# A change to a kernel

A Trainium2 kernel in raw Bass. Each change is traced through the code before it is run; then its result is given, and at the end why.

## The inputs

From the reference program:

~~~python
kernel_name = 'mk_conv_seq_d2_conv_nchw512_r2_df1198'
~~~

The reference program's inputs, by name, type and shape:

~~~text
x: float32 [4, 256, 32, 32]
L0_conv_wq: float32 [256, 256]
L0_conv_wk: float32 [256, 256]
L0_conv_wv: float32 [256, 256]
L0_conv_dw_kernel: float32 [768, 1, 5, 5]
L0_conv_pw_kernel: float32 [768, 8, 1, 1]
L0_conv_proj_kernel: float32 [256, 512, 1, 1]
L0_conv_bn_gamma: float32 [256]
L0_conv_bn_beta: float32 [256]
L0_conv_bn_mean: float32 [256]
L0_conv_bn_var: float32 [256]
L1_conv_f_w: float32 [256, 256]
L1_conv_f_b: float32 [256]
L1_conv_g_w: float32 [256, 256]
L1_conv_g_b: float32 [256]
L1_conv_h_w: float32 [256, 256]
L1_conv_h_b: float32 [256]
L1_conv_o_w: float32 [256, 256]
L1_conv_o_b: float32 [256]
~~~

## The kernel

This version passes the check below. Parts that the changes do not touch are left out, as marked.

~~~python
from contextlib import ExitStack
import numpy as np
import concourse.bass as bass
from concourse import mybir
ALU = mybir.AluOpType
ACT = mybir.ActivationFunctionType
AX = mybir.AxisListType
F32 = mybir.dt.float32
F32R = mybir.dt.float32r
P = 128
B = 4
C = 256
SIDE = 32
N = SIDE * SIDE
CK = C // P
HALF = N // 2
NB = N // P
D = 8
HEADS = C // D
HPT = P // D
TILES = 3 * CK
TAPS = 5
PAD = TAPS // 2
ROW = SIDE + PAD
IMG = (SIDE + 2 * PAD) * ROW + PAD
IMG += -IMG % 4
KV0 = PAD * ROW
RB = -(-SIDE * ROW // P)
SCW = P + 1
# ... lines 30 to 34 left out
NTAPS = TAPS * TAPS
MIDDLE = NTAPS // 2
TAP_ORDER = [MIDDLE] + [i for i in range(NTAPS) if i not in (MIDDLE, MIDDLE + 1)] + [MIDDLE + 1]
DVE_TILES = (2, 3, 0, 1)
POOL_TILES = (4, 5)
# ... lines 40 to 46 stand in the diff
PE_SHARED_TAPS = 10
PE_TAPS = [(PE_TILE, i) for i in range(NTAPS)] + [(PE_SHARED_TILE, i) for i in range(PE_SHARED_TAPS)]
# ... lines 49 to 51 left out
def pool_order(taps):
    own = [(t, i) for i in range(NTAPS) for t in POOL_TILES]
# ... lines 54 to 59 stand in the diff
FIRST_POOL_SEQ = pool_order([tap for tap in ALL_TAPS if tap not in PE_TAPS])
DVE_SEQ = [(t, i) for t in DVE_TILES for i in range(NTAPS) if (t, i) not in POOL_SEQ + LATE_SEQ]
DVE_TAPS, PRODUCTS = len(DVE_SEQ), len(POOL_SEQ)
# ... lines 63 to 66 left out
FIRST_ADD_SEQ = [tap for tap in FIRST_POOL_SEQ if tap not in POOL_STARTS]
POOL_ADDS = len(ADD_SEQ)
# ... lines 69 to 74 stand in the diff
TAPS_Q_RAW = (0, 1)
TAPS_MAX = (2, 2, 2, 2, 2, 2, 0, 1, 0, 0)
TAPS_ATT = (0, 0, 4, 4, 2, 2, 3, 5, 2, 1)
LATES_PWKV = (2, 1, 0, 1, 0, 1, 0, 0)
LATES_RAWKV = (3, 0, 0, 1, 6, 4, 5, 1)
PRODUCTS_RAWKV = (0, 0, 0, 1, 0, 1, 0, 0)
PRODUCTS_PWQ = 2
PRODUCTS_RAWQ = (0, 0, 1, 1)
PRODUCTS_KVT = (0, 0, 1, 0, 0, 1, 1, 1, 2)
PRODUCTS_MB = 3
PRODUCTS_X1 = (2, 1, 2, 0)
# ... lines 86 to 91 stand in the diff
FIRST_TAPS = 65
FIRST_WEIGHTS = 24
FIRST_PRODUCTS_RAWKV = (0, 0, 0, 1, 2, 0, 0, 2)
FIRST_PRODUCTS_KVT = (0, 1, 0, 0, 0, 0, 0, 0, 0)
FIRST_PRODUCTS_RAWQ = (0, 0, 0, 2)
FIRST_PRODUCTS_CONV = (10, 7, 6)
FIRST_PRODUCTS_M = 18
A_BANKS = 4
# ... lines 100 to 105 stand in the diff
QUARTER = N // QUARTERS
KD_STEP = HEADS + HPT
E_PAIR, T_PAIR = 0, 2
STORES = 4
def conv_seq_kernel(nc, x, wqkv, dw, pw, proj, bn, fgw, hw, ow, l1b, masks, out):
    with ExitStack() as ctx:
        def sb(name, shape, dt=F32):
# ... lines 113 to 119 stand in the diff
        t_lo = sb("t_lo", [P, CK, N], F32R)
        raw = sb("raw", [P, TILES, IMG])
        conv = sb("conv", [P, TILES, N])
        rows = sb("rows", [P, ROW_BUFS, N])
        q_raw = sb("q_raw", [P, 2, CK, N])
        prod = sb("prod", [P, PROD_BUFS, N])
        pt = sb("pt", [P, PT_BUFS, NB, P])
        kt = sb("kt", [P, RB, C])
        vt = sb("vt", [P, RB, CK, SCW + 1])
        x1 = sb("x1", [P, CK, N])
        x1_t = sb("x1_t", [P, NB, C])
        ht = sb("ht", [P, NB, C])
        wqkv_hi = sb("wqkv_hi", [P, CK, TILES * P], F32R)
        wqkv_lo = sb("wqkv_lo", [P, CK, TILES * P], F32R)
        fg = sb("fg", [P, CK, C])
# ... lines 135 to 137 left out
        proj_sb = sb("proj_sb", [P, 2 * CK, C])
        dw_sb = sb("dw_sb", [P, TILES, NTAPS])
        oh_w = sb("oh_w", [P, CK, C])
# ... lines 141 to 147 stand in the diff
        kd = sb("kd", [P, CK * KD_STEP])
        mb = sb("mb", [P, 2 * CK, C])
        den = sb("den", [P, QUARTER])
        stats = sb("stats", [P, CK, 2, 6])
        mv = sb("mv", [P, CK, 2])
        row_c = sb("row_c", [P, NB])
        late = rows[:, CK, :]
        qp = rows[:, 0:CK, :]
        ident = mask_sb[:, 0:P]
# ... lines 157 to 159 left out
        raw_img = raw[:, :, 0:(SIDE + 2 * PAD) * ROW].rearrange("p t (y x) -> p t y x", x=ROW)
# ... lines 161 to 167 left out
        bn_ve, bn_scale, bn_shift, minus_half = (small[:, i, 0:CK] for i in range(4))
        neg_max, row_sum, row_rcp = (small[:, i, :] for i in (5, 6, 7))
# ... lines 170 to 175 stand in the diff
        acc = ps[:, 6:8, :].rearrange("p a n -> p (a n)").rearrange("p (y x) -> p y x", x=SIDE)
# ... lines 177 to 183 stand in the diff
        weights_lo = sem("weights_lo")
        constants_set = sem("constants_set")
# ... lines 186 to 196 left out
        hi_ready = sem("hi_ready")
        lo_ready = sem("lo_ready")
        a_full = sem("a_full")
        a_free = sem("a_free")
        d_full = sem("d_full")
        d_free = sem("d_free")
        den_ready = sem("den_ready")
        bc_part = sem("bc_part")
        conv_dve = sem("conv_dve")
# ... lines 206 to 210 left out
        rstd_ready = sem("rstd_ready")
        x1_ready = sem("x1_ready")
        x1_hi = sem("x1_hi")
# ... lines 214 to 219 stand in the diff
        max_ready = sem("max_ready")
        exp_done = sem("exp_done")
# ... lines 222 to 225 left out
        A_AT, D_AT = {}, {}
        def lay_out(table, units, b, at):
            for name, n in units:
# ... lines 229 to 236 stand in the diff
            nx = b_ + 1 < B
# ... lines 238 to 252 stand in the diff
            return len(FIRST_POOL_SEQ) + (PRODUCTS + LATE) * b - PRODUCTS + n
        def add_count(b, n):
# ... lines 255 to 259 left out
        def a_bank(slot):
            return ps[:, slot % A_BANKS, :]
        def d_bank(slot):
            return ps[:, 4 + slot % D_BANKS, :]
        def split_lo(engine, b):
# ... lines 265 to 271 stand in the diff
        def weight(t, i):
            return dw_sb[:, t, TAP_ORDER[i]:TAP_ORDER[i] + 1]
        def tap_view(t, i):
            dy, dx = shift(i)
# ... lines 276 to 282 stand in the diff
        def inner(image, i):
            dy, dx = shift(i)
            return image[:, max(0, -dy):SIDE - max(0, dy), max(0, -dx):SIDE - max(0, dx)]
        def square(image):
            return image.rearrange("p (y x) -> p y x", x=SIDE)
        def diagonal(t, i):
            n = PE_TAPS.index((t, i))
            for buffer in (conv[:, PE_SHARED_TILE, :], ht[:, 0:4, :].rearrange("p a c -> p (a c)"),
# ... lines 291 to 293 left out
                n -= N // P
        block = ctx.enter_context(nc.Block())
# ... lines 296 to 302 stand in the diff
            load_x(0)
            sp.dma_start(mask_sb[:], masks).then_inc(conv_loaded, 16)
            sp.dma_start(dw_sb[:], dw).then_inc(conv_loaded, 16)
            sp.dma_start(bn_sb[:], bn).then_inc(conv_loaded, 16)
            sp.dma_start(l1b_sb[:], l1b).then_inc(w_loaded, 16)
            sp.dma_start(fg_st, fgw).then_inc(w_loaded, 16)
            sp.dma_start(hw_st, hw).then_inc(w_loaded, 16)
# ... lines 310 to 325 stand in the diff
                    sp.wait_ge(d_free, D_AT["v", b] + (q + 1) * NB // STORES)
                    sp.dma_start(out[b][:, blocks, :], x1_t[:, blocks, :]).then_inc(stored, 16)
            sp.wait_ge(stored, 16 * STORES * B)
        @block.tensor
        def _(pe):
            def a_slot(slot):
                if slot >= A_BANKS:
                    pe.wait_ge(a_free, slot - A_BANKS + 1)
                return a_bank(slot)
            def d_slot(slot):
                if slot >= D_BANKS:
                    pe.wait_ge(d_free, slot - D_BANKS + 1)
                return d_bank(slot)
            def split_product(dst, terms, before_lo=lambda: None):
                for k, (lh, ll, rh, rl) in enumerate(terms):
                    pe.matmul(dst, lh, rh, start=(k == 0), stop=False)
                    pe.matmul(dst, ll, rh, start=False, stop=False)
                before_lo()
# ... lines 344 to 366 stand in the diff
                    for i in range(taps):
                        dst, view = square(bank), tap_view(t, i)
                        y0, y1 = h * SIDE // 2, (h + 1) * SIDE // 2
                        if i > 0:
                            dy, dx = shift(i)
                            y0, y1 = max(y0, -dy), min(y1, SIDE - dy)
# ... lines 373 to 378 left out
                    mm.then_inc(a_full, 1)
            def scores(slot, kv_done, blocks):
                pe.wait_ge(a_free, kv_done)
                dst = d_slot(slot)
                for h in range(CK):
                    for j in range(blocks):
                        mm = pe.matmul(dst[:, h * C:h * C + SCW], kt[:, j, h * P:(h + 1) * P],
                                       vt[:, j, h, 0:SCW], start=(j == 0), stop=(j == blocks - 1))
                mm.then_inc(d_full, 1)
# ... lines 388 to 393 left out
            def denominators(slot, scores_slot, q, q_done):
                pe.wait_ge(d_free, scores_slot + 1)
                pe.wait_ge(a_free, q_done)
                dst = d_slot(slot)
                for h in range(CK):
                    for g in range(QUARTERS):
                        mm = pe.matmul(dst[HEADS * g:HEADS * (g + 1), 0:QUARTER], kd[:, HEADS * h:HEADS * (h + 1)],
                                       q[:, h, g * QUARTER:(g + 1) * QUARTER], start=(h == 0), stop=(h == CK - 1))
                mm.then_inc(d_full, 1)
# ... lines 403 to 409 left out
            def spread_denominators(slot, dens, h):
# ... lines 411 to 422 left out
                mm.then_inc(d_full, 2)
            def energy(b, i):
                if i > 0:
                    pe.wait_ge(exp_done, NB * b + i)
# ... lines 427 to 434 left out
            def p_transposes(b, i):
                pe.wait_ge(exp_done, NB * b + i + 1)
# ... lines 437 to 442 stand in the diff
                                          ident)
                    mm.then_inc(t_full, 1)
            def values(b, i):
                pe.wait_ge(t_free, 16 * b + 2 * (i + 1))
                dst = d_slot(D_AT["v", b] + i)
                for j in range(NB):
                    mm = pe.matmul(dst[:, 0:C], pt[:, i % PT_BUFS, j, :], ht[:, j, :],
                                   start=(j == 0), stop=(j == NB - 1))
# ... lines 451 to 457 stand in the diff
                        mm = pe.matmul(dst[:, i * C:(i + 1) * C], x1[:, k, n], oh_w[:, k, :],
                                       start=(k == 0), stop=(k == CK - 1))
                mm.then_inc(d_full, 1)
            def body(b):
                with_next = b + 1 < B
                pe.wait_ge(conv_dve, dve_count(b, KV_TAPS))
                pe.wait_ge(conv_pool, add_count(b, POOL_ADDS))
                for j in range(A_PWKV):
                    dst = a_slot(A_AT["pwkv", b] + j)
                    for t in range(CK, TILES):
                        c0 = (t - CK) * P
                        mm = pe.matmul(dst[:, c0:c0 + P], conv[:, t, j * P:(j + 1) * P], pw_sb[:, t, :],
# ... lines 470 to 483 stand in the diff
                            pe.wait_ge(conv_pool, late_add_count(b, LATE - 1))
# ... lines 485 to 500 stand in the diff
                    dst = d_slot(D_AT["proj", b] + u)
# ... lines 502 to 505 left out
                    mm.then_inc(d_full, 1)
                if with_next:
                    score_transposes(A_AT["st_raw", b + 1], D_AT["sc_raw", b + 1])
                output_weights(b, 0)
# ... lines 510 to 517 stand in the diff
                    for i in range(2):
                        for k in range(CK):
# ... lines 520 to 556 stand in the diff
                    spread_denominators(D_AT["bc_raw", b + 1], 2 * b + 3, 0)
# ... lines 558 to 561 left out
                for i in range(2, NB):
                    if i == NB // 2:
                        pe.wait_ge(d_free, D_AT["t", b] + D_T)
# ... lines 565 to 567 left out
                p_transposes(b, NB - 1)
                values(b, NB - 2)
# ... lines 570 to 576 stand in the diff
                    mm = pe.matmul(ps[:, 4, m * C:(m + 1) * C], hw_st[:, k, m * P:(m + 1) * P], ow_st[:, k, :],
# ... lines 578 to 585 left out
            for m in range(CK):
                cols = slice(m * P, (m + 1) * P)
# ... lines 588 to 592 left out
            for m in range(CK):
                cols = slice(m * P, (m + 1) * P)
# ... lines 595 to 600 left out
            for k in range(CK):
# ... lines 602 to 609 stand in the diff
            diagonal_conv(A_AT["conv_shared", 0], PE_SHARED_TILE, PE_SHARED_TAPS)
# ... lines 611 to 618 left out
                body(b)
# ... lines 620 to 639 stand in the diff
                for n in range(first, min(last, len(seq))):
                    t, i = seq[n]
                    if (t, i) in POOL_STARTS:
                        act.wait_ge(a_free, image_drained(b, t))
                        if b:
                            act.wait_ge(a_full, conv_read(b - 1, t))
                        dst, part = conv[:, t, :], False
                    else:
                        m = adds.index((t, i))
                        if b:
                            act.wait_ge(conv_pool, add_count(b, max(m - PROD_BUFS + 1, 0)))
                        elif m >= PROD_BUFS:
                            act.wait_ge(conv_pool, m - PROD_BUFS + 1)
                        dst, part = prod[:, m % PROD_BUFS, :], True
                    product(dst, t, i, part)
            def product(dst, t, i, part):
# ... lines 656 to 658 left out
                act.activation(dst, view, ACT.Copy, scale=weight(t, i)).then_inc(prod_ready, 1)
            def late_products(b, first, last):
                for n in range(first, min(last, LATE)):
# ... lines 662 to 674 stand in the diff
            def fused_weights(slot, kind):
                act.wait_ge(a_full, slot + 1)
                act.copy(mb[:, CK * kind:CK * (kind + 1), :],
                         a_bank(slot).rearrange("p (h m) -> p h m", h=CK)).then_inc(a_free, 1)
            def diagonal_conv(slot, t):
                for h in range(A_CONV):
                    act.wait_ge(a_full, slot + h + 1)
                    act.copy(conv[:, t, h * HALF:(h + 1) * HALF], a_bank(slot + h)).then_inc(a_free, 1)
            def body(b):
                with_next = b + 1 < B
                done, late_done = [0], [0]
                def lates(n):
                    late_products(b, late_done[0], late_done[0] + n)
                    late_done[0] += n
                def products(n):
                    if with_next and n:
# ... lines 691 to 704 stand in the diff
                    u = A_AT["pwq", b] + i
                    act.wait_ge(a_full, u + 1)
                    act.activation(qp[:, t, h * HALF:(h + 1) * HALF], a_bank(u), ACT.Relu).then_inc(a_free, 1)
                score_transposes(A_AT["st_pw", b])
                products(PRODUCTS_PWQ)
# ... lines 710 to 718 stand in the diff
                mm.then_inc(res_biased, 1)
                fused_weights(A_AT["mb_pw", b], 1)
                products(PRODUCTS_MB)
                for u, (c, h) in enumerate(UNITS):
                    cols = slice(h * HALF, (h + 1) * HALF)
                    act.wait_ge(x1_ready, D_PROJ * b + u + 1)
                    act.copy(x1[:, c, cols], d_bank(D_AT["proj", b] + u))
                    act.activation(hi[:, c, cols], d_bank(D_AT["proj", b] + u), ACT.Copy).then_inc(x1_hi, 1)
# ... lines 727 to 732 left out
                for u in range(A_X1T):
                    s = A_AT["x1t", b] + u
                    act.wait_ge(a_full, s + 1)
# ... lines 736 to 747 stand in the diff
                    products(PRODUCTS_T[u])
                def exps(i):
                    act.wait_ge(max_ready, NB * b + i + 1)
# ... lines 751 to 755 left out
                def transposed(i):
                    if i >= PT_BUFS:
                        act.wait_ge(d_full, D_AT["v", b] + i - PT_BUFS + 1)
# ... lines 759 to 773 left out
            act.activation(wqkv_hi[:], wqkv_st, ACT.Copy).then_inc(weights_hi, 1)
            split_x(0)
            done = [0]
            def products(n):
                conv_products(0, done[0], done[0] + n)
# ... lines 779 to 791 stand in the diff
            products(FIRST_PRODUCTS_CONV[1])
# ... lines 793 to 802 left out
        def _(dve):
            steps = [0]
            def step(op):
                op.then_inc(dve_step, 1)
                steps[0] += 1
                dve.wait_ge(dve_step, steps[0])
# ... lines 809 to 842 left out
            def scores(slot):
                dve.wait_ge(d_full, slot + 1)
                src = d_bank(slot).rearrange("p (h c) -> p h c", h=CK)
                dve.tensor_tensor(s_masked[:], src[:, :, 0:P], mask_blk.unsqueeze(1).to_broadcast([P, CK, P]), ALU.mult)
                heads = kd.rearrange("p (h g) -> p h g", g=KD_STEP)[:, :, 0:HPT]
                dve.tensor_tensor(heads, mask_head.unsqueeze(1).to_broadcast([P, CK, HPT]),
                                  src[:, :, P:P + 1].to_broadcast([P, CK, HPT]), ALU.mult).then_inc(d_free, 1)
            def denominators(slot):
                dve.wait_ge(d_full, slot + 1)
                dve.tensor_scalar(den[:], d_bank(slot)[:, 0:QUARTER], ATT_EPS, None, ALU.add).then_inc(d_free, 1)
                dve.wait_ge(d_free, slot + 1)
                dve.reciprocal(den[:], den[:]).then_inc(den_ready, 1)
            def scaled_queries(slot, q, t):
                for h in range(2):
                    u = 2 * t + h
                    cols = slice(h * HALF, (h + 1) * HALF)
                    dve.wait_ge(d_full, slot + u + 1)
                    dve.tensor_tensor(q[:, t, cols], q[:, t, cols], d_bank(slot + u), ALU.mult).then_inc(d_free, 1)
            def body(b):
                with_next = b + 1 < B
                done = [0]
                def taps(n):
                    if with_next:
                        last = min(done[0] + n, DVE_TAPS - CARRY)
                        conv_taps(b + 1, done[0], last)
                        done[0] = last
# ... lines 869 to 880 left out
                for u, (c, h) in enumerate(UNITS):
                    cols = slice(h * HALF, (h + 1) * HALF)
                    bank = d_bank(D_AT["proj", b] + u)
                    dve.wait_ge(d_full, D_AT["proj", b] + u + 1)
                    dve.scalar_tensor_tensor(bank, bank, bn_scale[:, c:c + 1], x1[:, c, cols],
                                             ALU.mult, ALU.add).then_inc(x1_ready, 1)
                    taps(TAPS_PROJ[2 * u])
                    dve.wait_ge(x1_hi, D_PROJ * b + u + 1)
                    op = dve.bn_stats(stats[:, c, h, :], x1[:, c, cols])
                    if h == 1:
                        step(op)
                        step(dve.bn_aggr(mv[:, c, :], stats[:, c, :, :]))
                        dve.tensor_scalar(stat_ve[:, c:c + 1], mv[:, c, 1:2], NORM_EPS, None,
                                          ALU.add).then_inc(var_ready, 1)
# ... lines 895 to 911 stand in the diff
                for k in range(CK):
# ... lines 913 to 929 stand in the diff
                    dve.scalar_tensor_tensor(t_lo[:, c, cols], d_bank(D_AT["t", b] + u),
# ... lines 931 to 939 stand in the diff
                        dve.tensor_reduce(neg_max[:, i:i + 1], ps[:, E_PAIR:E_PAIR + 2, :].rearrange("p a n -> p (a n)"),
                                          AX.X, ALU.max, negate=True).then_inc(row_max, 1)
                        dve.wait_ge(row_max, NB * b + i + 1)
                        dve.tensor_scalar(neg_max[:, i:i + 1], neg_max[:, i:i + 1], row_c[:, i:i + 1],
                                          row_c[:, i:i + 1], ALU.subtract, ALU.add).then_inc(max_ready, 1)
# ... lines 945 to 948 left out
                    if 1 <= i <= NB:
                        dve.wait_ge(exp_done, NB * b + i)
# ... lines 951 to 991 left out
        def _(pool):
# ... lines 993 to 996 left out
            def add(total, m, i):
# ... lines 998 to 1036 left out
def kernel(x, L0_conv_wq, L0_conv_wk, L0_conv_wv, L0_conv_dw_kernel, L0_conv_pw_kernel, L0_conv_proj_kernel,
# ... lines 1038 to 1042 left out
    kind, head, d = np.meshgrid(np.arange(3), np.arange(HEADS), np.arange(D), indexing="ij")
# ... lines 1044 to 1077 left out
~~~

## The check

Each version is built for the chip and then run in the instruction-level simulator with its race detector on. The run must end, and the outputs must be finite and agree with the reference within bounds. A version can fail by a data race, a semaphore race, a deadlock, NaN or inf, wrong values, a read of memory that it has not written, or a refusal by the build. The simulator fills memory that was never written with NaN and refuses most reads of bytes that still belong to an earlier tile.

## Change 1, to the kernel above

~~~diff
--- before.py
+++ after.py
@@ -40,7 +40,7 @@
 SHARED_TILE = 1
 LATE = 10
 SHARED_TAPS = 7
-PROD_BUFS = 3
+PROD_BUFS = 5
 KV_TILES = (2, 4, 5, 3)
 Q_TILES = (0, 1)
 PE_TILE, PE_SHARED_TILE = 5, 0
@@ -54,6 +54,7 @@
     for i in range(SHARED_TAPS):
         own.insert(SHARED_AT + 2 * i, (SHARED_TILE, LATE + i))
     return [tap for tap in own if tap in taps]
+SPLIT_TILES = (SHARED_TILE,)
 LATE_SEQ = [(SHARED_TILE, i) for i in range(LATE)]
 ALL_TAPS = [(t, i) for t in range(TILES) for i in range(NTAPS)]
 POOL_SEQ = pool_order(ALL_TAPS)
@@ -69,6 +70,7 @@
 TAPS_SCORES_PW, TAPS_DEN_PW, TAPS_SCORES_RAW, TAPS_DEN_RAW = 10, 4, 1, 0
 TAPS_Q_PW = (2, 3)
 TAPS_PROJ = (0, 1, 0, 0, 0, 0, 1, 2)
+TAPS_STAT = 0
 TAPS_HT = (0, 2, 0, 2)
 TAPS_FOLD = (1, 0)
 TAPS_T = (0, 2, 0, 1)
@@ -86,6 +88,7 @@
 PRODUCTS_X1T = (0, 2, 1, 0)
 PRODUCTS_FOLD = 1
 PRODUCTS_T = (1, 2, 0, 3)
+ROWS_AT = (3, 3, 2, 0)
 PRODUCTS_EXP = (2, 3, 4, 1, 1, 2, 1, 0, 0, 1)
 PRODUCTS_ATT = (1, 2, 2, 1, 1, 4, 3, 5, 0, 3)
 RSTD_AT = (15, 15)
@@ -100,6 +103,9 @@
 D_BANKS = 2
 A_RAWKV, A_RAWQ, A_KVT, A_PWQ, A_PWKV, A_X1T = 2 * len(KV_TILES), 2 * len(Q_TILES), RB, 2 * CK, NB, NB // 2
 A_CONV = 2
+A_TB = 2
+MIX = "qkkqkkqkkqkkk"
+DEN_AT = 3
 D_BC, D_PROJ, D_T, D_HT = 2 * CK, 2 * CK, 2 * CK, NB // 2
 UNITS = [(0, 0), (1, 0), (0, 1), (1, 1)]
 QUARTERS = 4
@@ -113,7 +119,6 @@
             return ctx.enter_context(nc.sbuf_tensor(name, shape, dt))
         def sem(name):
             return ctx.enter_context(nc.semaphore(name))
-        x_in = sb("x_in", [P, CK, N])
         hi = sb("hi", [P, CK, N], F32R)
         lo = sb("lo", [P, CK, N], F32R)
         t_hi = sb("t_hi", [P, CK, N], F32R)
@@ -141,7 +146,7 @@
         mask_sb = sb("mask_sb", [P, 2 * P + HPT + CK * P])
         bn_sb = sb("bn_sb", [P, 4, CK])
         l1b_sb = sb("l1b_sb", [P, 4, CK])
-        small = sb("small", [P, 16, 8])
+        small = sb("small", [P, 18, 8])
         oh_b = sb("oh_b", [P, C])
         s_masked = sb("s_masked", [P, CK, P])
         s_t = sb("s_t", [P, CK, P])
@@ -170,6 +175,7 @@
         u_b, row_v, row_c0 = small[:, 11, 0:CK], small[:, 11, CK:2 * CK], small[:, 11, 2 * CK:2 * CK + 1]
         rstd_mean, rstd_v, rstd_mean_v, t_b = (small[:, i, 0:CK] for i in range(12, 16))
         ones = small[:, 4, 0:1]
+        mean_terms, row_terms = small[:, 16, 0:CK + 1], small[:, 17, 0:NB]
         stat_ve, stat_rstd = (small[:, i, 0:CK] for i in (8, 9))
         bn_tmp = small[:, 10, 0:CK]
         ps = ctx.enter_context(nc.psum_tensor("ps", [P, 8, 512], F32))
@@ -177,7 +183,7 @@
         qkv_loaded = sem("qkv_loaded")
         conv_loaded = sem("conv_loaded")
         w_loaded = sem("w_loaded")
-        x_loaded = sem("x_loaded")
+        x_loaded = [sem("x_even_loaded"), sem("x_odd_loaded")]
         res_loaded = sem("res_loaded")
         stored = sem("stored")
         weights_hi = sem("weights_hi")
@@ -214,6 +220,8 @@
         stat_products = sem("stat_products")
         fold_ready = sem("fold_ready")
         fold_hi_ready = sem("fold_hi_ready")
+        t_bias_ready = sem("t_bias_ready")
+        row_consts = sem("row_consts")
         t_hi_ready = sem("t_hi_ready")
         e_full = sem("e_full")
         row_max = sem("row_max")
@@ -229,8 +237,15 @@
                 table[name, b] = at
                 at += n
             return at
+        def lay_out_mixed(b, at):
+            A_RQ[b] = [at + i for i, kind in enumerate(MIX) if kind == "q"]
+            A_KT[b] = [at + i for i, kind in enumerate(MIX) if kind == "k"]
+            return at + len(MIX)
+        A_RQ, A_KT = {}, {}
         a_end = lay_out(A_AT, [("raw_kv", A_RAWKV), ("kvt", A_KVT), ("raw_q", A_RAWQ), ("conv", A_CONV),
                                ("conv_shared", A_CONV), ("st_raw", 1), ("mb_raw", 1)], 0, 0)
+        A_KT[0] = [A_AT["kvt", 0] + j for j in range(A_KVT)]
+        A_RQ[0] = [A_AT["raw_q", 0] + u for u in range(A_RAWQ)]
         d_end = lay_out(D_AT, [("sc_raw", 1), ("den_raw", 1), ("bc_raw", D_BC)], 0, 0)
         A_FIRST, D_FIRST = a_end, d_end
         for b_ in range(B):
@@ -238,15 +253,21 @@
             a_end = lay_out(A_AT, [("pwkv", A_PWKV)], b_, a_end)
             a_end = lay_out(A_AT, [("raw_kv", A_RAWKV * nx)], b_ + 1, a_end)
             a_end = lay_out(A_AT, [("pwq", A_PWQ), ("st_pw", 1)], b_, a_end)
-            a_end = lay_out(A_AT, [("raw_q", A_RAWQ * nx), ("kvt", A_KVT * nx)], b_ + 1, a_end)
+            if nx:
+                a_end = lay_out_mixed(b_ + 1, a_end)
             a_end = lay_out(A_AT, [("mb_pw", 1)], b_, a_end)
             a_end = lay_out(A_AT, [("st_raw", nx), ("mb_raw", nx)], b_ + 1, a_end)
-            a_end = lay_out(A_AT, [("x1t", A_X1T)], b_, a_end)
+            a_end = lay_out(A_AT, [("x1t", A_X1T), ("tb", A_TB), ("row", 1)], b_, a_end)
+            assert A_AT["row", b_] % A_BANKS >= T_PAIR
             d_end = lay_out(D_AT, [("sc_pw", 1), ("den_pw", 1), ("bc_pw", D_BC)], b_, d_end)
             d_end = lay_out(D_AT, [("sc_raw", nx)], b_ + 1, d_end)
-            d_end = lay_out(D_AT, [("proj", D_PROJ), ("ht", D_HT), ("fold", 1), ("row", 1), ("t", D_T)], b_, d_end)
-            d_end = lay_out(D_AT, [("den_raw", nx), ("bc_raw", D_BC * nx)], b_ + 1, d_end)
+            d_end = lay_out(D_AT, [("proj", D_PROJ), ("ht", D_HT // 2), ("fold", 1), ("ht2", D_HT // 2)], b_, d_end)
+            d_end = lay_out(D_AT, [("den_raw", nx)], b_ + 1, d_end)
+            d_end = lay_out(D_AT, [("t", D_T)], b_, d_end)
+            d_end = lay_out(D_AT, [("bc_raw", D_BC * nx)], b_ + 1, d_end)
             d_end = lay_out(D_AT, [("v", NB)], b_, d_end)
+        def ht_slot(b, u):
+            return D_AT["ht", b] + u if u < D_HT // 2 else D_AT["ht2", b] + u - D_HT // 2
         def dve_count(b, n):
             return DVE_TAPS * b + n
         def product_count(b, n):
@@ -265,7 +286,7 @@
             for h in range(2):
                 engine.wait_ge(hi_ready, 2 * b + h + 1)
                 cols = slice(h * HALF, (h + 1) * HALF)
-                engine.tensor_tensor(lo[:, :, cols], x_in[:, :, cols], hi[:, :, cols].bitcast(F32),
+                engine.tensor_tensor(lo[:, :, cols], q_raw[:, b % 2, :, cols], hi[:, :, cols].bitcast(F32),
                                      ALU.subtract).then_inc(lo_ready, 1)
         def shift(i):
             return TAP_ORDER[i] // TAPS - PAD, TAP_ORDER[i] % TAPS - PAD
@@ -276,7 +297,7 @@
             o = (PAD + dy) * ROW + PAD + dx
             return raw[:, t, o:o + SIDE * ROW].rearrange("p (y x) -> p y x", x=ROW)[:, :, 0:SIDE]
         def image_drained(b, t):
-            return (A_AT["raw_q", b] + 2 * (Q_TILES.index(t) + 1) if t in Q_TILES
+            return (A_RQ[b][2 * Q_TILES.index(t) + 1] + 1 if t in Q_TILES
                     else A_AT["raw_kv", b] + 2 * (KV_TILES.index(t) + 1))
         def conv_read(b, t):
             return A_AT["pwq", b] + A_PWQ if t in Q_TILES else A_AT["pwkv", b] + A_PWKV
@@ -296,7 +317,7 @@
         @block.sync
         def _(sp):
             def load_x(b):
-                sp.dma_start(x_in[:], x[b]).then_inc(x_loaded, 16)
+                sp.dma_start(q_raw[:, b % 2], x[b]).then_inc(x_loaded[b % 2], 16)
             def load_residual(b):
                 sp.dma_start(x1[:], x[b]).then_inc(res_loaded, 16)
             sp.dma_start(wqkv_st, wqkv).then_inc(qkv_loaded, 16)
@@ -310,16 +331,15 @@
             sp.dma_start(ow_st, ow).then_inc(w_loaded, 16)
             sp.dma_start(pw_sb[:], pw).then_inc(w_loaded, 16)
             sp.dma_start(proj_sb[:], proj).then_inc(w_loaded, 16)
-            sp.wait_ge(lo_ready, 2)
             load_x(1)
             sp.wait_ge(a_free, A_FIRST)
             load_residual(0)
             for b in range(B):
                 if b + 2 < B:
-                    sp.wait_ge(lo_ready, 2 * (b + 2))
+                    sp.wait_ge(d_full, D_AT["proj", b] + D_PROJ)
                     load_x(b + 2)
                 if b + 1 < B:
-                    sp.wait_ge(d_full, D_AT["row", b] + 1)
+                    sp.wait_ge(a_full, A_AT["row", b] + 1)
                     load_residual(b + 1)
                 for q in range(STORES):
                     blocks = slice(q * NB // STORES, (q + 1) * NB // STORES)
@@ -344,23 +364,25 @@
                 for k, (lh, ll, rh, rl) in enumerate(terms):
                     mm = pe.matmul(dst, lh, rl, start=False, stop=(k == len(terms) - 1))
                 return mm
-            def raw_qkv(b, slot, tiles):
-                for u in range(2 * len(tiles)):
-                    t, h = tiles[u // 2], u % 2
-                    if u < 2:
-                        pe.wait_ge(lo_ready, 2 * b + h + 1)
-                    cols = slice(h * HALF, (h + 1) * HALF)
-                    split_product(a_slot(slot + u), [
-                        (wqkv_hi[:, k, t * P:(t + 1) * P], wqkv_lo[:, k, t * P:(t + 1) * P],
-                         hi[:, k, cols], lo[:, k, cols]) for k in range(CK)]).then_inc(a_full, 1)
-            def kv_transposes(b):
-                pe.wait_ge(a_free, A_AT["raw_kv", b] + A_RAWKV)
-                for j in range(A_KVT):
-                    dst = a_slot(A_AT["kvt", b] + j)
-                    for t in range(CK, TILES):
-                        c0 = (t - CK) * P
-                        mm = pe.transpose(dst[:, c0:c0 + P], raw[:, t, KV0 + j * P:KV0 + (j + 1) * P], ident)
-                    mm.then_inc(a_full, 1)
+            def raw_unit(b, slot, tiles, u):
+                t, h = tiles[u // 2], u % 2
+                if u < 2:
+                    pe.wait_ge(lo_ready, 2 * b + h + 1)
+                cols = slice(h * HALF, (h + 1) * HALF)
+                split_product(a_slot(slot), [
+                    (wqkv_hi[:, k, t * P:(t + 1) * P], wqkv_lo[:, k, t * P:(t + 1) * P],
+                     hi[:, k, cols], lo[:, k, cols]) for k in range(CK)]).then_inc(a_full, 1)
+            def raw_kv(b):
+                for u in range(A_RAWKV):
+                    raw_unit(b, A_AT["raw_kv", b] + u, KV_TILES, u)
+            def kv_transposes(b, j):
+                if j == 0:
+                    pe.wait_ge(a_free, A_AT["raw_kv", b] + A_RAWKV)
+                dst = a_slot(A_KT[b][j])
+                for t in range(CK, TILES):
+                    c0 = (t - CK) * P
+                    mm = pe.transpose(dst[:, c0:c0 + P], raw[:, t, KV0 + j * P:KV0 + (j + 1) * P], ident)
+                mm.then_inc(a_full, 1)
             def diagonal_conv(slot, t, taps):
                 for h in range(A_CONV):
                     bank = a_slot(slot + h)
@@ -437,6 +459,8 @@
                 for u in range(2):
                     if i > 0:
                         pe.wait_ge(t_free, 16 * b + 2 * (i - 1) + u + 1)
+                    elif u == 0:
+                        pe.wait_ge(a_free, A_AT["row", b] + 1)
                     for j in range(4):
                         key = (4 * u + j) * P
                         mm = pe.transpose(ps[:, T_PAIR + u, j * P:(j + 1) * P], rows[:, i % ROW_BUFS, key:key + P],
@@ -451,7 +475,7 @@
                 mm.then_inc(d_full, 1)
             def output_weights(b, u):
                 pe.wait_ge(x1_hi, D_PROJ * b + (CK if u < D_HT // 2 else D_PROJ))
-                dst = d_slot(D_AT["ht", b] + u)
+                dst = d_slot(ht_slot(b, u))
                 for i in range(2):
                     n = slice((2 * u + i) * P, (2 * u + i + 1) * P)
                     for k in range(CK):
@@ -470,14 +494,15 @@
                                        start=True, stop=True)
                     mm.then_inc(a_full, 1)
                 if with_next:
-                    raw_qkv(b + 1, A_AT["raw_kv", b + 1], KV_TILES)
+                    raw_kv(b + 1)
                 scores(D_AT["sc_pw", b], A_AT["pwkv", b] + A_PWKV, NB)
                 for i in range(A_PWQ):
                     t, h = i // 2, i % 2
                     cols = slice(h * HALF, (h + 1) * HALF)
                     dst = a_slot(A_AT["pwq", b] + i)
-                    if i == 0:
-                        pe.wait_ge(conv_dve, dve_count(b, DVE_TAPS))
+                    if h == 0:
+                        pe.wait_ge(conv_dve, dve_count(b, DVE_SEQ.index((t, NTAPS - 1)) + 1 if t not in SPLIT_TILES
+                                                       else DVE_TAPS))
                     mm = pe.matmul(dst, pw_sb[:, t, :], conv[:, t, cols], start=True, stop=(t != SHARED_TILE))
                     if t == SHARED_TILE:
                         if h == 0:
@@ -485,16 +510,19 @@
                         mm = pe.matmul(dst, pw_sb[:, t, :], late[:, cols], start=False, stop=True)
                     mm.then_inc(a_full, 1)
                 score_transposes(A_AT["st_pw", b], D_AT["sc_pw", b])
-                if with_next:
-                    raw_qkv(b + 1, A_AT["raw_q", b + 1], Q_TILES)
-                denominators(D_AT["den_pw", b], D_AT["sc_pw", b], qp, A_AT["pwq", b] + A_PWQ)
-                if with_next:
-                    kv_transposes(b + 1)
+                units = MIX if with_next else ""
+                for n in range(max(len(units), DEN_AT + 1)):
+                    if n == DEN_AT:
+                        denominators(D_AT["den_pw", b], D_AT["sc_pw", b], qp, A_AT["pwq", b] + A_PWQ)
+                    if units[n:n + 1] == "q":
+                        raw_unit(b + 1, A_AT["st_pw", b] + 1 + n, Q_TILES, units[:n].count("q"))
+                    elif units[n:n + 1] == "k":
+                        kv_transposes(b + 1, units[:n].count("k"))
                 spread_denominators(D_AT["bc_pw", b], 2 * b + 2, 0)
                 fused_weights(A_AT["mb_pw", b], A_AT["st_pw", b], 1)
                 spread_denominators(D_AT["bc_pw", b], 2 * b + 2, 1)
                 if with_next:
-                    scores(D_AT["sc_raw", b + 1], A_AT["kvt", b + 1] + A_KVT, RB)
+                    scores(D_AT["sc_raw", b + 1], A_KT[b + 1][-1] + 1, RB)
                 pe.wait_ge(a_free, A_AT["mb_pw", b] + 1)
                 pe.wait_ge(d_free, D_AT["bc_pw", b] + D_BC)
                 for u, (c, h) in enumerate(UNITS):
@@ -510,8 +538,6 @@
                 output_weights(b, 1)
                 if with_next:
                     fused_weights(A_AT["mb_raw", b + 1], A_AT["st_raw", b + 1], 0)
-                output_weights(b, 2)
-                output_weights(b, 3)
                 pe.wait_ge(x1_hi, D_PROJ * (b + 1))
                 for u in range(A_X1T):
                     dst = a_slot(A_AT["x1t", b] + u)
@@ -520,37 +546,44 @@
                             n = (2 * u + i) * P
                             mm = pe.transpose(dst[:, i * C + k * P:i * C + (k + 1) * P], x1[:, k, n:n + P], ident)
                     mm.then_inc(a_full, 1)
+                dst = a_slot(A_AT["tb", b])
+                pe.wait_ge(stat_products, b + 1)
+                for c in range(CK):
+                    for k in range(CK):
+                        mm = pe.matmul(dst[:, c:c + 1], fg[:, k, c * P:(c + 1) * P], rstd_mean[:, k:k + 1],
+                                       start=(k == 0), stop=(k == CK - 1))
+                for k in range(CK):
+                    mm = pe.matmul(dst[:, CK:CK + 1], rstd_mean_v[:, k:k + 1].to_broadcast([P, P]), ones,
+                                   start=(k == 0), stop=(k == CK - 1))
+                mm.then_inc(a_full, A_TB)
                 dst = d_slot(D_AT["fold", b])
+                pe.wait_ge(rstd_ready, CK * (b + 1))
                 for c in range(CK):
-                    pe.wait_ge(rstd_ready, CK * b + c + 1)
                     for k in range(CK):
                         mm = pe.matmul(dst[:, k * C + c * P:k * C + (c + 1) * P],
                                        stat_rstd[:, c:c + 1].to_broadcast([P, P]), ident, start=True, stop=True)
                 mm.then_inc(d_full, 1)
-                dst = d_slot(D_AT["row", b])
-                pe.wait_ge(stat_products, b + 1)
-                for c in range(CK):
-                    for k in range(CK):
-                        mm = pe.matmul(dst[:, NB + c:NB + c + 1], fg[:, k, c * P:(c + 1) * P], rstd_mean[:, k:k + 1],
-                                       start=(k == 0), stop=(k == CK - 1))
-                for k in range(CK):
-                    mm = pe.matmul(dst[:, NB + CK:NB + CK + 1], rstd_mean_v[:, k:k + 1].to_broadcast([P, P]), ones,
-                                   start=(k == 0), stop=(k == CK - 1))
-                for i in range(NB):
-                    for k in range(CK):
-                        mm = pe.matmul(dst[:, i:i + 1], x1[:, k, i * P:(i + 1) * P], rstd_v[:, k:k + 1],
-                                       start=(k == 0), stop=(k == CK - 1))
-                mm.then_inc(d_full, 1)
+                output_weights(b, 2)
+                output_weights(b, 3)
+                if with_next:
+                    denominators(D_AT["den_raw", b + 1], D_AT["sc_raw", b + 1], q_raw[:, (b + 1) % 2],
+                                 A_RQ[b + 1][-1] + 1)
+                terms = a_slot(A_AT["row", b])
+                blocks = 0
                 pe.wait_ge(d_free, D_AT["fold", b] + 1)
                 for u, (c, h) in enumerate(UNITS):
                     cols, m = slice(h * HALF, (h + 1) * HALF), slice(c * P, (c + 1) * P)
                     split_product(d_slot(D_AT["t", b] + u),
                                   [(fold_hi[:, k, m], fold_lo[:, k, m], hi[:, k, cols], lo[:, k, cols])
                                    for k in range(CK)]).then_inc(d_full, 1)
-                if with_next:
-                    denominators(D_AT["den_raw", b + 1], D_AT["sc_raw", b + 1], q_raw[:, (b + 1) % 2],
-                                 A_AT["raw_q", b + 1] + A_RAWQ)
-                pe.wait_ge(a_free, A_AT["x1t", b] + A_X1T)
+                    for i in range(blocks, blocks + ROWS_AT[u]):
+                        for k in range(CK):
+                            mm = pe.matmul(terms[:, i:i + 1], x1[:, k, i * P:(i + 1) * P], rstd_v[:, k:k + 1],
+                                           start=(k == 0), stop=(k == CK - 1))
+                        if i == NB - 1:
+                            mm.then_inc(a_full, 1)
+                    blocks += ROWS_AT[u]
+                pe.wait_ge(a_free, A_AT["row", b])
                 pe.wait_ge(d_free, D_AT["t", b] + CK)
                 energy(b, 0)
                 if with_next:
@@ -570,7 +603,7 @@
                 values(b, NB - 1)
                 pe.wait_ge(t_free, 16 * (b + 1))
             pe.wait_ge(weights_lo, 1)
-            raw_qkv(0, A_AT["raw_kv", 0], KV_TILES)
+            raw_kv(0)
             pe.wait_ge(w_loaded, W_LOADS)
             for m in range(CK):
                 for k in range(CK):
@@ -602,8 +635,10 @@
                 mm = pe.matmul(vec[:, 2 * CK:2 * CK + 1], f_b[:, k:k + 1].to_broadcast([P, P]), g_b[:, k:k + 1],
                                start=(k == 0), stop=(k == CK - 1))
             mm.then_inc(vec_full, 1)
-            kv_transposes(0)
-            raw_qkv(0, A_AT["raw_q", 0], Q_TILES)
+            for j in range(A_KVT):
+                kv_transposes(0, j)
+            for u in range(A_RAWQ):
+                raw_unit(0, A_RQ[0][u], Q_TILES, u)
             pe.wait_ge(a_free, A_AT["raw_q", 0] + A_RAWQ)
             pe.wait_ge(diagonals_ready, 1)
             diagonal_conv(A_AT["conv", 0], PE_TILE, NTAPS)
@@ -620,20 +655,21 @@
         @block.scalar
         def _(act):
             def split_x(b):
-                act.wait_ge(x_loaded, 16 * (b + 1))
+                act.wait_ge(x_loaded[b % 2], 16 * (b // 2 + 1))
                 for h in range(2):
                     cols = slice(h * HALF, (h + 1) * HALF)
-                    act.activation(hi[:, :, cols], x_in[:, :, cols], ACT.Copy).then_inc(hi_ready, 1)
-            def raw_qkv(b, slot, tiles, products):
-                for u in range(2 * len(tiles)):
-                    t, h = tiles[u // 2], u % 2
-                    act.wait_ge(a_full, slot + u + 1)
-                    src = a_bank(slot + u)
-                    if t < CK:
-                        act.activation(q_raw[:, b % 2, t, h * HALF:(h + 1) * HALF], src, ACT.Relu)
-                    y0 = PAD + h * SIDE // 2
-                    act.copy(raw_img[:, t, y0:y0 + SIDE // 2, PAD:PAD + SIDE],
-                             src.rearrange("p (y x) -> p y x", x=SIDE)).then_inc(a_free, 1)
+                    act.activation(hi[:, :, cols], q_raw[:, b % 2, :, cols], ACT.Copy).then_inc(hi_ready, 1)
+            def raw_unit(b, slot, t, h):
+                act.wait_ge(a_full, slot + 1)
+                src = a_bank(slot)
+                if t < CK:
+                    act.activation(q_raw[:, b % 2, t, h * HALF:(h + 1) * HALF], src, ACT.Relu)
+                y0 = PAD + h * SIDE // 2
+                act.copy(raw_img[:, t, y0:y0 + SIDE // 2, PAD:PAD + SIDE],
+                         src.rearrange("p (y x) -> p y x", x=SIDE)).then_inc(a_free, 1)
+            def raw_kv(b, products):
+                for u in range(A_RAWKV):
+                    raw_unit(b, A_AT["raw_kv", b] + u, KV_TILES[u // 2], u % 2)
                     products(u)
             def conv_products(b, first, last):
                 seq, adds = (POOL_SEQ, ADD_SEQ) if b else (FIRST_POOL_SEQ, FIRST_ADD_SEQ)
@@ -662,13 +698,11 @@
                     if n > 0:
                         act.wait_ge(conv_pool, late_add_count(b, max(n - PROD_BUFS, 0)))
                     product(late if n == 0 else prod[:, (n - 1) % PROD_BUFS, :], *LATE_SEQ[n], n > 0)
-            def keys_values(slot, units, products):
-                for j in range(units):
-                    act.wait_ge(a_full, slot + j + 1)
-                    src = a_bank(slot + j)
-                    act.activation(kt[:, j, :], src[:, 0:C], ACT.Relu)
-                    act.copy(vt[:, j, :, 0:P], src[:, C:2 * C].rearrange("p (h d) -> p h d", h=CK)).then_inc(a_free, 1)
-                    products(j)
+            def keys_values(slot, j):
+                act.wait_ge(a_full, slot + 1)
+                src = a_bank(slot)
+                act.activation(kt[:, j, :], src[:, 0:C], ACT.Relu)
+                act.copy(vt[:, j, :, 0:P], src[:, C:2 * C].rearrange("p (h d) -> p h d", h=CK)).then_inc(a_free, 1)
             def score_transposes(slot):
                 act.wait_ge(a_full, slot + 1)
                 act.copy(s_t[:], a_bank(slot)[:, 0:C].rearrange("p (h m) -> p h m", h=CK)).then_inc(a_free, 1)
@@ -691,14 +725,13 @@
                         lates(LATE)
                         conv_products(b + 1, done[0], done[0] + n)
                         done[0] += n
-                def spread(counts):
-                    return lambda u: products(counts[u])
-                keys_values(A_AT["pwkv", b], A_PWKV, lambda u: lates(LATES_PWKV[u]))
+                for j in range(A_PWKV):
+                    keys_values(A_AT["pwkv", b] + j, j)
+                    lates(LATES_PWKV[j])
                 if with_next:
                     act.wait_ge(conv_dve, dve_count(b, KV_TAPS))
                     act.wait_ge(conv_pool, add_count(b, POOL_ADDS))
-                    raw_qkv(b + 1, A_AT["raw_kv", b + 1], KV_TILES,
-                            lambda u: (lates(LATES_RAWKV[u]), products(PRODUCTS_RAWKV[u])))
+                    raw_kv(b + 1, lambda u: (lates(LATES_RAWKV[u]), products(PRODUCTS_RAWKV[u])))
                 lates(LATE)
                 for i in range(A_PWQ):
                     t, h = i // 2, i % 2
@@ -710,9 +743,17 @@
                 if with_next:
                     act.wait_ge(conv_dve, dve_count(b, DVE_TAPS))
                     act.wait_ge(conv_pool, late_add_count(b, LATE - 1))
-                    raw_qkv(b + 1, A_AT["raw_q", b + 1], Q_TILES, spread(PRODUCTS_RAWQ))
                     act.wait_ge(d_full, D_AT["sc_pw", b] + 1)
-                    keys_values(A_AT["kvt", b + 1], A_KVT, spread(PRODUCTS_KVT))
+                    u, j = 0, 0
+                    for kind in MIX:
+                        if kind == "q":
+                            raw_unit(b + 1, A_RQ[b + 1][u], Q_TILES[u // 2], u % 2)
+                            products(PRODUCTS_RAWQ[u])
+                            u += 1
+                        else:
+                            keys_values(A_KT[b + 1][j], j)
+                            products(PRODUCTS_KVT[j])
+                            j += 1
                 act.wait_ge(res_loaded, 16 * (b + 1))
                 for k in range(CK):
                     mm = act.activation(x1[:, k, :], x1[:, k, :], ACT.Identity, bias=bn_shift[:, k:k + 1])
@@ -736,12 +777,17 @@
                     act.copy(x1_t[:, 2 * u:2 * u + 2, :],
                              a_bank(s).rearrange("p (i c) -> p i c", i=2)).then_inc(a_free, 1)
                     products(PRODUCTS_X1T[u])
+                act.wait_ge(a_full, A_AT["tb", b] + A_TB)
+                act.copy(mean_terms, a_bank(A_AT["tb", b])[:, 0:CK + 1]).then_inc(a_free, A_TB)
                 act.wait_ge(fold_ready, b + 1)
                 act.activation(fold_hi[:], d_bank(D_AT["fold", b]).rearrange("p (k m) -> p k m", k=CK),
                                ACT.Copy).then_inc(fold_hi_ready, 1)
                 products(PRODUCTS_FOLD)
-                act.wait_ge(d_free, D_AT["row", b] + 1)
+                act.wait_ge(t_bias_ready, b + 1)
                 for u, (c, h) in enumerate(UNITS):
+                    if u == D_T - 1:
+                        act.wait_ge(a_full, A_AT["row", b] + 1)
+                        act.copy(row_terms, a_bank(A_AT["row", b])[:, 0:NB]).then_inc(a_free, 1)
                     act.wait_ge(d_full, D_AT["t", b] + u + 1)
                     act.activation(t_hi[:, c, h * HALF:(h + 1) * HALF], d_bank(D_AT["t", b] + u),
                                    ACT.Identity, bias=t_b[:, c:c + 1]).then_inc(t_hi_ready, 1)
@@ -779,13 +825,17 @@
                 done[0] += n
             act.wait_ge(conv_loaded, CONV_LOADS)
             act.wait_ge(images_cleared, 1)
-            raw_qkv(0, A_AT["raw_kv", 0], KV_TILES, lambda u: products(FIRST_PRODUCTS_RAWKV[u]))
+            raw_kv(0, lambda u: products(FIRST_PRODUCTS_RAWKV[u]))
             act.wait_ge(oh_full, 1)
             act.copy(oh_w[:], ps[:, 4, :].rearrange("p (k m) -> p k m", k=CK)).then_inc(oh_w_ready, 1)
             act.wait_ge(fg_full, 1)
             act.copy(fg[:], ps[:, 5, :].rearrange("p (k m) -> p k m", k=CK)).then_inc(fg_ready, 1)
-            keys_values(A_AT["kvt", 0], A_KVT, lambda u: products(FIRST_PRODUCTS_KVT[u]))
-            raw_qkv(0, A_AT["raw_q", 0], Q_TILES, lambda u: products(FIRST_PRODUCTS_RAWQ[u]))
+            for j in range(A_KVT):
+                keys_values(A_KT[0][j], j)
+                products(FIRST_PRODUCTS_KVT[j])
+            for u in range(A_RAWQ):
+                raw_unit(0, A_RQ[0][u], Q_TILES[u // 2], u % 2)
+                products(FIRST_PRODUCTS_RAWQ[u])
             split_x(1)
             products(FIRST_PRODUCTS_CONV[0])
             diagonal_conv(A_AT["conv", 0], PE_TILE)
@@ -895,17 +945,19 @@
                     dve.tensor_tensor(lo[:, c, cols], bank, hi[:, c, cols].bitcast(F32),
                                       ALU.subtract).then_inc(d_free, 1)
                     taps(TAPS_PROJ[2 * u + 1])
-                for u in range(D_HT):
-                    s = D_AT["ht", b] + u
-                    if u == D_HT // 2:
-                        dve.wait_ge(rstd_ready, CK * (b + 1))
-                        step(dve.tensor_tensor(rstd_mean, stat_rstd, mv[:, :, 0], ALU.mult))
-                        dve.tensor_tensor(rstd_v, stat_rstd, row_v, ALU.mult)
-                        dve.tensor_tensor(rstd_mean_v, rstd_mean, row_v, ALU.mult).then_inc(stat_products, 1)
+                def transformed(u):
+                    s = ht_slot(b, u)
                     dve.wait_ge(d_full, s + 1)
                     dve.tensor_tensor(ht[:, 2 * u:2 * u + 2, :], d_bank(s).rearrange("p (i c) -> p i c", i=2),
                                       oh_b[:].unsqueeze(1).to_broadcast([P, 2, C]), ALU.add).then_inc(d_free, 1)
                     taps(TAPS_HT[u])
+                transformed(0)
+                transformed(1)
+                dve.wait_ge(rstd_ready, CK * (b + 1))
+                step(dve.tensor_tensor(rstd_mean, stat_rstd, mv[:, :, 0], ALU.mult))
+                dve.tensor_tensor(rstd_v, stat_rstd, row_v, ALU.mult)
+                dve.tensor_tensor(rstd_mean_v, rstd_mean, row_v, ALU.mult).then_inc(stat_products, 1)
+                taps(TAPS_STAT)
                 s = D_AT["fold", b]
                 folded = d_bank(s).rearrange("p (k m) -> p k m", k=CK)
                 dve.wait_ge(d_full, s + 1)
@@ -913,17 +965,18 @@
                     op = dve.scalar_tensor_tensor(folded[:, k, :], fg[:, k, :], stat_rstd[:, k:k + 1], folded[:, k, :],
                                                   ALU.mult, ALU.mult)
                 op.then_inc(fold_ready, 1)
+                dve.wait_ge(a_free, A_AT["tb", b] + A_TB)
+                step(dve.tensor_tensor(t_b, u_b, mean_terms[:, 0:CK], ALU.subtract))
+                dve.tensor_tensor(t_b, t_b, stat_rstd, ALU.mult).then_inc(t_bias_ready, 1)
                 taps(TAPS_FOLD[0])
                 dve.wait_ge(fold_hi_ready, b + 1)
                 dve.tensor_tensor(fold_lo[:], folded, fold_hi[:].bitcast(F32), ALU.subtract).then_inc(d_free, 1)
-                s = D_AT["row", b]
-                dve.wait_ge(d_full, s + 1)
-                bank = d_bank(s)
-                step(dve.tensor_tensor(t_b, u_b, bank[:, NB:NB + CK], ALU.subtract))
-                step(dve.tensor_tensor(t_b, t_b, stat_rstd, ALU.mult))
-                dve.tensor_scalar(row_c[:], bank[:, 0:NB], bank[:, NB + CK:NB + CK + 1], row_c0,
-                                  ALU.subtract, ALU.add).then_inc(d_free, 1)
                 taps(TAPS_FOLD[1])
+                transformed(2)
+                transformed(3)
+                if with_next:
+                    denominators(D_AT["den_raw", b + 1])
+                    taps(TAPS_DEN_RAW)
                 for u, (c, h) in enumerate(UNITS):
                     cols = slice(h * HALF, (h + 1) * HALF)
                     dve.wait_ge(t_hi_ready, D_T * b + u + 1)
@@ -931,9 +984,10 @@
                                              t_b[:, c:c + 1], t_hi[:, c, cols].bitcast(F32),
                                              ALU.add, ALU.subtract).then_inc(d_free, 1)
                     taps(TAPS_T[u])
-                if with_next:
-                    denominators(D_AT["den_raw", b + 1])
-                    taps(TAPS_DEN_RAW)
+                dve.wait_ge(a_free, A_AT["row", b] + 1)
+                dve.tensor_scalar(row_c[:], row_terms, mean_terms[:, CK:CK + 1], row_c0,
+                                  ALU.subtract, ALU.add).then_inc(row_consts, 1)
+                dve.wait_ge(row_consts, b + 1)
                 for i in range(NB + 2):
                     if i < NB:
                         dve.wait_ge(e_full, NB * b + i + 1)
~~~

### Trace

1. The diff, hunk by hunk.
- `PROD_BUFS` goes from 3 to 5. `SPLIT_TILES`, `TAPS_STAT`, `ROWS_AT`, `A_TB`, `MIX` and `DEN_AT` are new.
- `x_in` goes; `small` grows to 18 rows, with `mean_terms` in row 16 and `row_terms` in row 17. `x_loaded` becomes two semaphores; `t_bias_ready` and `row_consts` are new.
- A slots: raw_q and kvt interleave by `MIX`; "tb" (2 slots) and "row" move to A. D slots: fold sits between the ht halves, and den_raw precedes t.
- `split_lo`, `load_x` and `split_x` use `q_raw[:, b % 2]`. SP's load waits change.
- PE: per-unit raw and kvt, a per-tile conv_dve wait, tb before fold, row matmuls among t, and new waits before energy and p_transposes.
- ACT: mixed drain, plus copies of tb and row. DVE: reordered ht, stats, fold, t_b, denominators and row_c.

2. Space. `prod` gains 2 × 4096 = 8192 bytes per partition, `x_in` gives back CK·N·4 = 8192, and `small` adds 64. Net growth is 64 bytes; the full total cannot be formed. The new semaphores add three; the Trainium skill's front page gives 256.

3. Do five `prod` buffers hold? Add m uses m % 5 and waits `max(m - PROD_BUFS + 1, 0)`: m=5 waits for 1 add (m=0 done), m=12 for 8. Late n uses (n-1) % 5 and waits n-5 adds: n=6 waits for 1, which frees n=1's buffer. Both follow the constant. Pool's read index is left out.

4. x in `q_raw`. Batch 0: x(0) lands in half 0 and x(1) in half 1. Can ACT's Relu overwrite x before `lo` has read it? The Relu into `q_raw` waits `a_full`. PE reached raw_q after raw_kv, whose u=0 and 1 wait `lo_ready` 2b+1 and 2b+2. Closed.
Can x(2) overwrite live queries? SP waits `d_full >= D_AT["proj", b] + D_PROJ`. Proj is the last reader of `q_raw[b % 2]`, and it waits on `d_free` for bc. In body b, the mix, den_raw and bc_raw touch the other half. Semaphore counts: x0 and x2 give 16 and 32 on the even one, x1 and x3 on the odd one; `16 * (b // 2 + 1)` agrees. x2 is issued long after x0 landed, so no two DMAs in flight share a semaphore.
`load_x(1)` loses its wait. Whether a staging view or diagonal lies in `q_raw` is in lines left out; no printed one does.

5. A slots. RB = ceil(1088/128) = 9. The prologue is 8+9+4+2+2+1+1 = 27. b=0: pwkv 27, raw_kv 35, pwq 43, st_pw 47, mix 48..60 (4 q, 9 k), mb_pw 61, st_raw 62, mb_raw 63, x1t 64..67, tb 68..69, row 70, end 71. Each batch with a next takes 44, so row is at 70, 114, 158, bank 2. b=3: start 159, x1t 173, tb 177, row 179, bank 3. The assertion holds. PE's `A_AT["st_pw", b] + 1 + n` is 48+n, matching `A_RQ` = 48, 51, 54, 57.

6. Two-slot tb. `a_slot(68)` waits a_free 65, so bank 0 is drained. PE adds 2 (a_full 70), and ACT waits 70 and adds 2 to a_free. Row's `a_slot(70)` waits 67, so slot 66 in bank 2 is drained. Does energy on banks 0 and 1 collide? It waits `a_free >= 70`: x1t and tb are drained, and only row in bank 2 or 3 remains. p_transposes(0) writes banks 2 and 3 and waits `A_AT["row", b] + 1`. Both pairs are ordered.

7. Mix. ACT waits conv_dve, conv_pool and sc_pw before overwriting raw, `kt` and `vt`. PE's transposes wait for raw_kv at j=0. sc_raw waits `A_KT[b + 1][-1] + 1` = 61, after every drain. In b=3 `units` is empty, the range is 4, and only the denominators run at n=3. Denominators need a_free 47 and d_free sc_pw+1, neither of which depends on the mix.
Could ACT wait on its own drain? A shared tile 1 start waits for slot 57's drain. Products before that: 2 (raw_kv) + 2 (pwq) + 1 (q) + 2 (k) = 7, against 5 before. It would block only if the shared insert lay at position 5 or 6; that constant is left out, so no fault can be claimed.

8. conv_dve per tile. `DVE_SEQ` runs tiles 2, 3, 0, then 8 taps of tile 1: 83. Tile 0's wait is 75 and tile 1's is 83. In batch 0 PE takes ten taps of tile 0; the credit for them must still reach 83, as the kept wait on DVE_TAPS shows. Credited within tile 0 it gives 75 at tile 0's end; credited later it only waits longer. A credit before tile 0 would not fit that argument, and the crediting line is left out.

9. D slots at b=0: sc_pw 6, den_pw 7, bc 8..11, sc_raw 12, proj 13..16, ht 17..18, fold 19, ht2 20..21, den_raw 22, t 23..26, bc_raw 27..30, v 31. PE issues in that order, and DVE frees in it: ht0, ht1, fold_lo, ht2, ht3, den_raw, t. Slot 21 waits d_free 20, which is fold's release.

10. Cycle hunt at the tail. DVE: ht0, ht1, rstd, stat_products. PE: tb, then fold. ACT: x1t, tb copy, then fold_ready. DVE: fold, wait tb, t_b, fold_hi. ACT has given the same number of products before blocking as before the change, so whatever rstd waits on Pool has equal progress. PE's ow2, ow3, den and t follow. Row finishes after t unit 2 (3+3+2 = 8 blocks), ACT copies it before unit 3's activation, and PE's unit 3 needs only d_free 25 (t units 0 and 1). No cycle.

11. New names. `mean_terms` is written by ACT before a_free 70; DVE waits it. `row_terms` is written before a_free 71; DVE waits that, then `row_consts` before row_c's use. `t_b` reaches ACT by `t_bias_ready`, and DVE's later reads follow `t_hi_ready`. Next batch's ACT write of `mean_terms` follows stat_products, which DVE issues after row_c. Row columns are closed groups one after another in a bank, so each start clears no open group; the PSUM page says the clear touches bits and not data. Two pointer scalars share fp32, as the VectorE page asks.

12. `x1` reload waits `a_full >= row + 1`; row is PE's last read of x1, and ow2 and ow3 precede it on PE, where matmuls complete in order. `rstd_v` is written before the stat_products op on the FIFO engine.

13. No fault follows from the printed lines. The riskiest access is the DMA of x(b+2) over live `q_raw`, closed by `sp.wait_ge(d_full, D_AT["proj", b] + D_PROJ)`. Residual risk is hidden aliasing of `q_raw`, and the shared start position. The forecast is a pass.

Verdict before the run: it passes the check (chance of passing: 81 in 100).

### Result

The version passed the check.

## Why change 1 passed

A near version failed with a semaphore race:

~~~text
SemaphoreRace: Activation (I-3006) waits for semaphore $103 x_loaded >= 16, which can be met by SP (I-53) (incremented it to 16) and also by SP (I-63) (incremented it to 32): on hardware the wait may pass after either.
~~~

From that version to this one:

~~~diff
--- before.py
+++ after.py
@@ -184,5 +184,5 @@
         conv_loaded = sem("conv_loaded")
         w_loaded = sem("w_loaded")
-        x_loaded = sem("x_loaded")
+        x_loaded = [sem("x_even_loaded"), sem("x_odd_loaded")]
         res_loaded = sem("res_loaded")
         stored = sem("stored")
@@ -318,5 +318,5 @@
         def _(sp):
             def load_x(b):
-                sp.dma_start(q_raw[:, b % 2], x[b]).then_inc(x_loaded, 16)
+                sp.dma_start(q_raw[:, b % 2], x[b]).then_inc(x_loaded[b % 2], 16)
             def load_residual(b):
                 sp.dma_start(x1[:], x[b]).then_inc(res_loaded, 16)
@@ -656,5 +656,5 @@
         def _(act):
             def split_x(b):
-                act.wait_ge(x_loaded, 16 * (b + 1))
+                act.wait_ge(x_loaded[b % 2], 16 * (b // 2 + 1))
                 for h in range(2):
                     cols = slice(h * HALF, (h + 1) * HALF)
~~~

The place easiest to break is the load of x. `sp.wait_ge(lo_ready, 2)` before `load_x(1)` is gone, so x[0] and x[1] can both be in flight, into separate halves `q_raw[:, b % 2]`. What keeps this right is `.then_inc(x_loaded[b % 2], 16)` with `act.wait_ge(x_loaded[b % 2], 16 * (b // 2 + 1))`.

The near version kept one `x_loaded`. Its message says that ACT's wait for 16 can be met by SP I-53 (to 16) or SP I-63 (to 32). These are likely `load_x(0)` and `load_x(1)`; the message names instructions, not source lines.

The deciding rule is in the message, and the Trainium skill's DMA page agrees: engines finish independently, so two DMAs in flight on one semaphore can fill each other's count. ACT could then read a half of x that has not fully landed. That harm on a chip was not run.

In the kernel before the change, the removed wait protected the single semaphore: `lo_ready` reaching 2 implies that ACT had passed its x wait.

Now each semaphore's next load follows `sp.wait_ge(d_full, D_AT["proj", b] + D_PROJ)`, which comes after that batch's wait was met. Even counts are 16 and 32 for x[0] and x[2]; odd counts are 16 and 32 for x[1] and x[3].

The trace in hindsight. Step 4 decided it: it paired the even and odd counts and found that no two loads in flight share a semaphore. The near version's message confirms that this risk was real. Step 13 named another access, the load over live `q_raw`, as the riskiest.

The recounted slots hold: row at 70, 114, 158 and 179, and `DVE_SEQ` at 75 and 83.

Some closures rested on left-out lines: the last reader of `q_raw` in step 4, the shared start position in step 7, the tap credit in step 8, and the last reader of `x1` in step 12. The pass settles these for the simulator's run.

To carry over. When a change removes the wait between two DMAs that increment one semaphore, check whether both can be in flight; if so, check that each has its own semaphore or that every wait counts both, and that reuse of one follows the earlier load's met wait or its full increment.
